# A change to a kernel

A Trainium2 kernel in raw Bass. Each change is traced through the code before it is run; then its result is given, and at the end why.

## The inputs

From the reference program:

~~~python
kernel_name = 'mk_gnn_resnorm_d4_gnn_r32_555e2f'
~~~

The reference program's inputs, by name, type and shape:

~~~text
x: float32 [3125, 64]
src: int32 [50000]
dst: int32 [50000]
edge_type_65: int32 [50000]
edge_weight: float32 [50000]
L0_gnn_W1: float32 [64, 64]
L0_gnn_a_src1: float32 [8, 8]
L0_gnn_a_dst1: float32 [8, 8]
L0_gnn_b1: float32 [64]
L0_gnn_W2: float32 [64, 64]
L0_gnn_a_src2: float32 [8, 8]
L0_gnn_a_dst2: float32 [8, 8]
L0_gnn_b2: float32 [64]
L0_gnn_W3: float32 [64, 64]
L0_gnn_a_src3: float32 [8, 8]
L0_gnn_a_dst3: float32 [8, 8]
L0_gnn_b3: float32 [64]
L1_gnn_W: float32 [2, 65, 64, 64]
L1_gnn_root: float32 [2, 64, 64]
L1_gnn_bias: float32 [2, 64]
L1_gnn_res_W: float32 [2, 64, 64]
L1_gnn_res_b: float32 [2, 64]
L2_gnn_eps: float32 [1]
L3_gnn_W1: float32 [64, 64]
L3_gnn_b1: float32 [64]
L3_gnn_gamma1: float32 [64]
L3_gnn_beta1: float32 [64]
L3_gnn_W2: float32 [64, 64]
L3_gnn_b2: float32 [64]
L3_gnn_gamma2: float32 [64]
L3_gnn_beta2: float32 [64]
~~~

## The kernel

This version passes the check below. Parts that the changes do not touch are left out, as marked.

~~~python
from contextlib import ExitStack, contextmanager
import concourse.bass as bass
from concourse import mybir
F32 = mybir.dt.float32
I32 = mybir.dt.int32
BF16 = mybir.dt.bfloat16
ALU = mybir.AluOpType
ACT = mybir.ActivationFunctionType
X = mybir.AxisListType.X
P = 128
NODES, D = 3125, 64
EDGES = 50000
HEADS, C = 8, 8
REL = 65
TILES = -(-NODES // P)
LAST = NODES - (TILES - 1) * P
CHUNKS = -(-EDGES // P)
EB = -(-CHUNKS // P)
STEPS = CHUNKS + TILES
HALF = 8
ITERS = STEPS // (2 * HALF)
KB = 16
KG = STEPS // KB
SL = KG * P
PITCH, PERBANK = 84, 6
BANKS = -(-TILES // PERBANK)
CW = REL + 2
# ... lines 28 to 32 left out
    def __init__(self, sem, base=0):
        self.sem, self.base = sem, base
    def wait(self, eng, count):
        eng.wait_ge(self.sem, count + self.base)
class Order:
    def __init__(self, eng, sem):
        self.eng, self.sem, self.total, self.loop_at = eng, sem, 0, None
    def done(self, ins):
        ins.then_inc(self.sem, 1)
        self.total += 1
    def wait(self):
        if self.loop_at is None:
            self.eng.wait_ge(self.sem, self.total)
        else:
            reg, first, per, base = self.loop_at
            self.eng.wait_ge(self.sem, reg * per + (self.total - first * per))
    def then(self, ins):
        self.done(ins)
        self.wait()
    @contextmanager
    def loop(self, reg, first, last, per):
        base = self.total
# ... lines 55 to 59 left out
def build(nc, a, out):
    with ExitStack() as ctx:
        def sb(name, shape, dt=F32):
            return ctx.enter_context(nc.sbuf_tensor(name, shape, dt))
        def sem(name):
            return ctx.enter_context(nc.semaphore(name))
        def dram(name, shape, dt=F32):
            return nc.dram_tensor(name, shape, dt).ap()
        arena = sb("arena", [P, 5 * SL])
        raw = arena[:, 0:4 * EB * P].bitcast(I32).rearrange("p (q b e) -> p q b e", q=4, b=EB)
        lists = arena[:, 4 * EB * P:8 * EB * P].rearrange("p (q b e) -> p q b e", q=4, b=EB)
        pick = arena[:, 8 * EB * P:8 * EB * P + EB * STEPS].rearrange("p (b s) -> p b s", b=EB)
        logit = arena[:, 0:SL].rearrange("p (s h) -> p s h", h=HEADS)
# ... lines 73 to 113 stand in the diff
        ends = sb("ends", [P, TILES - 1])
        joins = sb("joins", [P, SL + 1], BF16)
        in_first = sb("in_first", [P, SL], BF16)
        in_last = sb("in_last", [P, SL], BF16)
        rows = sb("rows", [1, 12, P])
        cols = sb("cols", [P, 2])
        wn = sb("wn", [D, D])
        vecs = sb("vecs", [P, 4, D])
# ... lines 122 to 127 stand in the diff
        gat_table = dram("gat_table", [TILES * P, D + HEADS])
# ... lines 129 to 134 stand in the diff
            k = min(PERBANK, TILES - b * PERBANK)
            v = m[:, b * 512:b * 512 + k * PITCH].rearrange("p (t c) -> p t c", c=PITCH)
            return v[:, :, col:col + n], slice(b * PERBANK, b * PERBANK + k)
        HV = 2 * ITERS
        shared = {}
        def signal(name, base=0):
            if name not in shared:
                shared[name] = sem(name)
            return Signal(shared[name], base)
        class Round:
            def __init__(self, n, name, kind, layer=0):
# ... lines 146 to 150 left out
                self.hot = signal("hot", HV * n)
                self.summed = signal("summed", HV * n)
                self.acc_read = signal("acc_read", n)
# ... lines 154 to 161 stand in the diff
                    self.back = [signal(f"back{q}", q2) for q in range(2)]
                    self.msgs = signal("msgs", HV * m)
                    self.acc_clear = signal("acc_clear", m)
# ... lines 165 to 194 left out
        const_ready, ends_counted, ends_summed = sem("const_ready"), sem("ends_counted"), sem("ends_summed")
# ... lines 196 to 208 left out
        def halves(eng, body, last=ITERS):
# ... lines 210 to 214 left out
        def tiles_by_two(eng, body):
            body(0, 0, True)
            body(1, 1, True)
# ... lines 218 to 224 stand in the diff
            sp.dma_start(x[:, 0:TILES - 1, :],
                         a["x"][0:(TILES - 1) * P, :].rearrange("(t p) f -> p t f", p=P)).then_inc(loaded, 16)
            sp.dma_start(x[0:LAST, TILES - 1, :], a["x"][(TILES - 1) * P:, :]).then_inc(loaded, 16)
# ... lines 228 to 237 left out
            for pj, r in gats:
                l = r.layer + 1
                if r.layer:
                    gats[r.layer - 1][1].finished.wait(sp, 1)
                sp.dma_start(wn[:], a[f"L0_gnn_W{l}"]).then_inc(pj.w.sem, 16)
                for k, n in enumerate((f"L0_gnn_a_src{l}", f"L0_gnn_a_dst{l}")):
# ... lines 244 to 250 stand in the diff
                      .then_inc(r.spilled[q].sem, 16)
                halves(sp, store)
                for q in range(2):
                    r.spilled[q].wait(sp, 16 * ITERS)
                r.taken.wait(sp, HV)
# ... lines 256 to 259 left out
                      .then_inc(r.back[q].sem, 16)
                halves(sp, load)
            for ex, r in rels:
# ... lines 263 to 278 stand in the diff
                tiles_by_two(sp, store)
            for r in (gin, wgin):
                r.table_ready.wait(sp, 1)
                sp.dma_start(x_table.rearrange("(t p) f -> p t f", p=P), x[:]).then_inc(r.table[0].sem, 16)
# ... lines 283 to 292 left out
            sp.wait_ge(out_written, 32)
        @block.gpsimd
        def _(pool):
# ... lines 296 to 302 stand in the diff
                    r.table[0].wait(pool, 16 * (TILES - TILES // 2))
                    r.table[1].wait(pool, 16 * (TILES // 2))
                else:
                    r.table[0].wait(pool, 16)
                def body(i, q, peeled):
                    r.staged.wait(pool, i * 2 + (q + 1))
                    pool.sem_inc(gather_begun, 1)
                    for k in range(HALF):
                        pool.indirect_dma_start(
                            out=ring[:, q, k, 0:width], out_offset=None, in_=table,
                            in_offset=bass.IndirectOffsetOnAxis(ap=idx_now[:, q, k:k + 1], axis=0),
                        ).then_inc(r.gathered[q].sem, 16)
# ... lines 315 to 322 left out
        def _(act):
            def stage_half(r, half, q):
                idx = rel_idx if r.kind == "rel" else src_idx
                act.copy(idx_now[:, q, :], idx[:, bass.ds(half * HALF, HALF)]).then_inc(r.staged.sem, 1)
# ... lines 327 to 332 left out
            def project(pj, src):
                pj.inp.wait(act, 1)
                def body(i, peeled):
                    if not peeled:
                        pj.tr.wait(act, i)
                    act.copy(xs[:], src[:, bass.ds(i * 5, 5), :]).then_inc(pj.xs.sem, 1)
                    pj.tr.wait(act, i + 1)
                    if not peeled:
                        pj.mm.wait(act, i)
                    act.copy(xT[:, 0:4, :], ps[0:D, 5, :].rearrange("p (a n) -> p a n", a=4))
                    act.copy(xT[:, 4, :], ps[0:D, 6, 0:P]).then_inc(pj.xT.sem, 1)
# ... lines 344 to 350 left out
            for g in range(KG):
                act.wait_ge(keys_T, g + 1)
                act.copy(logit_T[:, g * P:(g + 1) * P], ps[:, 5 + g % 2, 0:P]).then_inc(keys_out, 1)
            for g in range(KG):
                act.wait_ge(starts, g + 1)
                act.copy(first.rearrange("p (k g) -> p k g", g=KG)[:, :, g],
                         ps[:, 5 + g % 2, 0:P].rearrange("p (k h) -> p k h", h=HEADS)[:, :, 0]).then_inc(starts_out, 1)
            for pj, r in gats:
# ... lines 359 to 361 left out
                def body(i, q, peeled, ahead=True):
                    if ahead:
                        if not (peeled and q == 0):
# ... lines 365 to 376 stand in the diff
                for g in range(2 * KG):
                    dst = logit_T if g < KG else own_T
                    r.to_heads.wait(act, g + 1)
# ... lines 380 to 391 left out
            def stage_all(r):
                table_written(r)
                stage_half(r, 0, 0)
                def body(i, q, peeled):
                    if not (peeled and q == 0):
                        r.summed.wait(act, i * 2 + q)
                    stage_half(r, i * 2 + (q + 1), 1 - q)
                halves(act, body, ITERS - 1)
# ... lines 400 to 418 stand in the diff
            stage_all(gin)
            sqrt(3, small[:, 1, 0:TILES])
# ... lines 421 to 426 left out
        def _(pe):
            def project(pj):
                pj.w.wait(pe, 64)
                def body(i, peeled):
                    pj.xs.wait(pe, i + 1)
                    if not peeled:
                        pj.xT.wait(pe, i)
                        pe.sem_inc(tile_begun, 1)
                    for k in range(5):
                        ins = pe.transpose(ps[0:D, 5 + k // 4, (k % 4) * P:(k % 4 + 1) * P], xs[:, k, :], ident[:])
                    ins.then_inc(pj.tr.sem, 1)
                    pj.xT.wait(pe, i + 1)
                    if not peeled:
                        pj.out.wait(pe, i)
                    for k in range(5):
                        ins = pe.matmul(ps[:, 7, k * D:(k + 1) * D], xT[:, k, :], wn[:], start=True, stop=True)
                    ins.then_inc(pj.mm.sem, 1)
                body(0, True)
                with pe.Fori(1, 5) as i:
# ... lines 446 to 455 stand in the diff
            pe.wait_ge(picks_ready, 1)
            for q in range(4):
                for b in range(EB):
                    ins = pe.matmul(ps[:, q, 0:STEPS], lists[:, q, b, :], pick[:, b, :],
                                    start=b == 0, stop=b == EB - 1)
            ins.then_inc(picked, 1)
            pe.wait_ge(keys_ready, 1)
            for g in range(KG):
                if g >= 2:
                    pe.wait_ge(keys_out, g - 1)
                pe.transpose(ps[:, 5 + g % 2, 0:P], smax2[:, g * P:(g + 1) * P], ident[:]).then_inc(keys_T, 1)
            pe.wait_ge(keys_out, KG)
            pe.transpose(ps[0:1, 7, 0:P], logit_T[:, 0:1], ident[:])
            pe.transpose(ps[0:1, 7, P:2 * P], logit_T[:, SL - 1:SL], ident[:]).then_inc(key_rows, 1)
# ... lines 470 to 472 left out
            for g in range(KG):
                if g >= 2:
                    pe.wait_ge(starts_out, g - 1)
                pe.transpose(ps[:, 5 + g % 2, 0:P], own_T[:, g * P:(g + 1) * P], ident[:]).then_inc(starts, 1)
            for pj, r in gats:
                pe.wait_ge(starts_out, KG)
                project(pj)
                r.table_ready.wait(pe, 1)
                if r.layer == 0:
                    clear_sums()
# ... lines 483 to 509 stand in the diff
                    if g % KG == 0:
                        r.regrouped.wait(pe, 1 + g // KG)
                    if g >= 2:
                        r.to_heads_out.wait(pe, g - 1)
                    pe.transpose(ps[:, 5 + g % 2, 0:P], (smax if g < KG else smax2)[:, (g % KG) * P:(g % KG + 1) * P],
                                 ident[:]).then_inc(r.to_heads.sem, 1)
                r.scanned.wait(pe, 1)
                pe.transpose(ps[0:1, 7, 0:P], smax2[:, SL - 1:SL], ident[:])
                pe.transpose(ps[0:1, 7, P:2 * P], smax[:, 0:1], ident[:]).then_inc(r.ends_T.sem, 1)
# ... lines 519 to 522 left out
                for g in range(2 * KG):
                    if g % KG == 0:
                        r.exped.wait(pe, 1 + g // KG)
                    if g >= 2:
                        r.to_edges_out.wait(pe, g - 1)
                    pe.transpose(ps[:, 5 + g % 2, 0:P], (logit_T if g < KG else own_T)[:, (g % KG) * P:(g % KG + 1) * P],
                                 ident[:]).then_inc(r.to_edges.sem, 1)
                r.acc_clear.wait(pe, 1)
                clear_sums()
                def add(i, q, peeled):
                    at = places(i, q)
                    r.msgs.wait(pe, i * 2 + (q + 1))
                    for k in range(HALF):
                        ins = pe.matmul(flat[:, bass.ds(at[k], D + 2 * HEADS)], onehot[:, q, k, :], msg[:, q, k, :],
                                        start=False, stop=False, skip_group_check=True)
                    ins.then_inc(r.summed.sem, 1)
                halves(pe, add)
            def add_gathered(r, before):
                before.acc_read.wait(pe, 1)
                clear_sums()
                def add(i, q, peeled):
                    at = places(i, q)
                    r.hot.wait(pe, i * 2 + (q + 1))
                    r.gathered[q].wait(pe, i * (16 * HALF) + 16 * HALF)
                    for k in range(HALF):
                        ins = pe.matmul(flat[:, bass.ds(at[k], D)], onehot[:, q, k, :], ring[:, q, k, 0:D],
                                        start=False, stop=False, skip_group_check=True)
                    ins.then_inc(r.summed.sem, 1)
                halves(pe, add)
# ... lines 552 to 563 stand in the diff
                            ex.out_a.wait(pe, t * 4)
                        if n == 1 and not zeroth:
                            ex.out_v.wait(pe, t * 6)
                        if n == 7:
                            ex.out_v.wait(pe, t * 6 + 1)
# ... lines 569 to 576 stand in the diff
                add_gathered(r, before)
            add_gathered(gin, rels[1][1])
# ... lines 579 to 586 left out
        def _(v):
            own_order = Order(v, v_own)
            then, done, wait = own_order.then, own_order.done, own_order.wait
# ... lines 590 to 595 left out
            v.memset(zero[:], 0.0).then_inc(pads_set, 1)
            done(v.memset(ones[:], 1.0))
            done(v.memset(tile_of[:], 0.0))
            done(v.memset(joins[:, 0:1], -BIG))
            done(v.memset(joins[:, SL:SL + 1], -BIG))
            done(v.memset(rows[:], -BIG))
# ... lines 602 to 607 stand in the diff
            then(v.scalar_tensor_tensor(lists[:, 2], raw[:, 1], float(REL), raw[:, 2], ALU.mult, ALU.add))
            dsts = lists[:, 0].rearrange("p b e -> p (b e)")
            below = msg[:].rearrange("p a b c -> p (a b c)")[:, 0:EB * P]
            for t in range(TILES - 1):
                then(v.tensor_scalar(below, dsts, float((t + 1) * P), None, ALU.is_lt))
                then(v.tensor_reduce(ends[:, t:t + 1], below, X, ALU.add))
            v.sem_inc(ends_counted, 1)
            v.wait_ge(ends_summed, 1)
# ... lines 616 to 646 stand in the diff
            v.wait_ge(keys_out, KG)
            flags = smax
            for o, i0, i1 in ((joins[:, 1:SL], logit_T[:, 1:SL], logit_T[:, 0:SL - 1]),
# ... lines 650 to 653 left out
                else:
                    at = 0 if o.name == in_first[:].name else SL - 1
# ... lines 656 to 671 left out
            done(v.tensor_scalar(own_T, joins[:, 0:SL], -1.0, None, ALU.is_lt))
            v.wait_ge(start_col, 1)
# ... lines 674 to 683 stand in the diff
                                              ALU.is_equal, ALU.mult)
                return ins
            def project(pj, dst, bias=None):
                pj.w.wait(v, 64)
                def body(i):
                    pj.mm.wait(v, i + 1)
                    o = dst[:, bass.ds(i * 5, 5), :]
                    p = ps[:, 7, 0:5 * D].rearrange("p (a f) -> p a f", f=D)
                    if bias is None:
                        v.tensor_copy(o, p).then_inc(pj.out.sem, 1)
                    else:
                        v.tensor_tensor(o, p, bias.unsqueeze(1).broadcast_to([P, 5, D]), ALU.add).then_inc(pj.out.sem, 1)
# ... lines 696 to 698 left out
            def layernorm(n):
# ... lines 700 to 704 left out
                then(v.tensor_tensor(w2[:], cent, cent, ALU.mult))
                then(v.tensor_reduce(s[:, 1], w2[:], X, ALU.add))
                v.tensor_scalar(s[:, 1], s[:, 1], 1.0 / D, EPS, ALU.mult, ALU.add).then_inc(var_ready, 1)
# ... lines 708 to 713 stand in the diff
                    m, ts = of_bank(flat, b, 0, n)
                    done(v.tensor_copy(dst[:, ts, 0:n], m))
# ... lines 716 to 719 left out
            sm = [small[:, k, :].rearrange("p (t h) -> p t h", h=HEADS) for k in range(6)]
            for pj, r in gats:
                v.sem_inc(pj.inp.sem, 1)
                project(pj, h_of)
                for k, o in ((0, as_of), (1, sm[0])):
                    then(v.tensor_tensor(w1[:], h_of, vecs[:, k, :].unsqueeze(1).broadcast_to(wide), ALU.mult))
# ... lines 726 to 785 stand in the diff
                v.sem_inc(r.acc_clear.sem, 1)
                v.tensor_copy(apart(smax), logit.rearrange("p (k g) h -> p g k h", g=KG)).then_inc(r.regrouped.sem, 1)
                r.regrouped.wait(v, 1)
                v.tensor_copy(apart(smax2), own.rearrange("p (k g) h -> p g k h", g=KG)).then_inc(r.regrouped.sem, 1)
                r.to_heads_out.wait(v, 2 * KG)
# ... lines 791 to 806 left out
                v.tensor_tensor(logit_T, logit_T, smax, ALU.subtract).then_inc(r.less_max.sem, 1)
                v.tensor_tensor(own_T, own_T, smax, ALU.subtract).then_inc(r.less_max.sem, 1)
                r.to_edges_out.wait(v, 2 * KG)
                v.wait_ge(starts_out, KG)
                then(v.tensor_tensor(own, own, first[:].unsqueeze(2).broadcast_to([P, STEPS, HEADS]), ALU.mult))
                def weigh(i, q, peeled):
                    at = i * (2 * HALF) + q * HALF
# ... lines 814 to 819 left out
                    v.tensor_tensor(msg[:, q, :, 0:D].rearrange("p s (h c) -> p s h c", c=C),
                                    ring[:, q, :, 0:D].rearrange("p s (h c) -> p s h c", c=C),
                                    logit[:, bass.ds(at, HALF), :].unsqueeze(3).broadcast_to([P, HALF, HEADS, C]),
                                    ALU.mult).then_inc(r.msgs.sem, 1)
                halves(v, weigh)
                read_sums(r, u, D + 2 * HEADS)
                ex, exs = u[:, :, D:D + HEADS], u[:, :, D + HEADS:D + 2 * HEADS]
# ... lines 827 to 842 left out
            def sum_round(r, scale):
                def body(i, q, peeled):
                    at = i * (2 * HALF) + q * HALF
                    if not peeled:
                        r.summed.wait(v, i * 2 + (q - 1))
                    one_hots(at, q, scale).then_inc(r.hot.sem, 1)
# ... lines 849 to 856 stand in the diff
                        ex_.mm.wait(v, t * 9 + (n + 1))
                        v.tensor_copy(stage[:, slot, n * 512:(n + 1) * 512], ps[:, n % 7, :]).then_inc(ex_.out_v.sem, 1)
                    ex_.mm.wait(v, t * 9 + 9)
                    v.tensor_copy(stage[:, slot, 8 * 512:REL * D], ps[:, 1, 0:REL * D - 8 * 512]).then_inc(ex_.out_v.sem, 1)
                    v.tensor_copy(rr[:, bass.ds(t, 1), :].squeeze(1), ps[:, 1, REL * D - 8 * 512:CW * D - 8 * 512])\
# ... lines 862 to 868 stand in the diff
                then(v.tensor_tensor(w1[:], w1[:], bias(0), ALU.add))
                then(v.tensor_scalar(w2[:], w2[:], 0.0, None, ALU.max))
# ... lines 871 to 884 left out
            for l, pj in enumerate(bns):
                v.sem_inc(pj.inp.sem, 1)
                project(pj, w1, vecs[:, 0, :])
                every_tile = lambda m: m.unsqueeze(1).broadcast_to(wide)
                last = w1[:, TILES - 1, :]
# ... lines 890 to 931 left out
~~~

## The check

Each version is built for the chip and then run in the instruction-level simulator with its race detector on. The run must end, and the outputs must be finite and agree with the reference within bounds. A version can fail by a data race, a semaphore race, a deadlock, NaN or inf, wrong values, a read of memory that it has not written, or a refusal by the build. The simulator fills memory that was never written with NaN and refuses most reads of bytes that still belong to an earlier tile. The race detector takes semaphore waits and drains, with what follows from them, as order. Queue order serves between TensorE's matmuls and transposes, except in the row-tile case below; on another engine it does not order a compute instruction's write after an earlier compute instruction's read, whatever the distance. It also counts as data races, when nothing orders them, two engines on one PSUM bank and 32-partition quadrant, reads included; two matmuls from different row tiles of one tiling mode into one bank and quadrant; and two Pool instructions in which different Q7 cores both read or both write the same 16 partitions, the cores being counted from each operand's start partition. A wait on an engine's compute instruction covers its earlier compute instructions. Most reads of SBUF or PSUM bytes last written under another tensor's name are refused, padding included.

## Change 1, to the kernel above

~~~diff
--- before.py
+++ after.py
@@ -73,41 +73,48 @@
         own = arena[:, SL:2 * SL].rearrange("p (s h) -> p s h", h=HEADS)
         logit_T, own_T = arena[:, 2 * SL:3 * SL], arena[:, 3 * SL:4 * SL]
         smax, smax2 = arena[:, 4 * SL:5 * SL], arena[:, 0:SL]
-        rel_w = arena[0:D, 0:CW * D]
-        stage = arena[:, CW * D:3 * CW * D].rearrange("p (s c) -> p s c", s=2)
-        rr = arena[:, 3 * CW * D:3 * CW * D + TILES * 2 * D].rearrange("p (t c) -> p t c", t=TILES)
+        stage = arena[:, 0:2 * REL * D].rearrange("p (s c) -> p s c", s=2)
+        w_full = arena[:, 0:CW * D]
+        w_part = [arena[:, 2 * REL * D + n * CW * D // 2:2 * REL * D + (n + 1) * CW * D // 2].bitcast(BF16)
+                  for n in range(3)]
         ring = sb("ring", [P, 2, HALF, D + HEADS])
         onehot = sb("onehot", [P, 2, HALF, P])
-        onehot_T = sb("onehot_T", [P, 2, HALF, P])
+        onehot_h = sb("onehot_h", [P, 2, HALF, P], BF16)
+        onehot_T = sb("onehot_T", [P, 2, HALF, P], BF16)
         msg = sb("msg", [P, 2, HALF, D + 2 * HEADS])
-        relhot = sb("relhot", [P, 2, HALF, REL])
-        relsel = msg[:].rearrange("p a s c -> p (a s c)")[:, 0:HALF * REL].rearrange("p (s c) -> p s c", c=REL)
-        gz = sb("gz", [P, HALF, HEADS])
+        relhot = sb("relhot", [P, 2, HALF, REL], BF16)
+        relsel = msg[:].rearrange("p a s c -> p (a s c)")[:, 0:2 * HALF * REL].rearrange("p (a s c) -> p a s c", a=2, c=REL)
+        gz = sb("gz", [P, 2, HALF, HEADS])
         idx_now = sb("idx_now", [P, 2, HALF], I32)
-        nodeq = sb("nodeq", [P, BANKS * 512])
-        ht = sb("ht", [P, TILES, D + HEADS])
+        nodeq = sb("nodeq", [P, 3, BANKS * 512], BF16)
+        gat_nodes = sb("gat_nodes", [P, TILES * (2 * D + 3 * HEADS)])
+        ht = gat_nodes[:, 0:TILES * (D + HEADS)].rearrange("p (t c) -> p t c", t=TILES)
+        u = gat_nodes[:, TILES * (D + HEADS):].rearrange("p (t c) -> p t c", t=TILES)
+        x3 = gat_nodes[:, 0:TILES * 3 * D // 2].bitcast(BF16).rearrange(
+            "p (t c) -> p t c", t=TILES)
         x = sb("x", [P, TILES, D])
         y = sb("y", [P, TILES, D])
-        u = sb("u", [P, TILES, D + 2 * HEADS])
         w1 = sb("w1", [P, TILES, D])
         w2 = sb("w2", [P, TILES, D])
         small = sb("small", [P, 6, TILES * HEADS])
         iota = sb("iota", [P, P])
         ident = sb("ident", [P, P])
+        iota_h = sb("iota_h", [P, P], BF16)
+        ident_h = sb("ident_h", [P, P], BF16)
         ones = sb("ones", [P, P])
         iota_rel = sb("iota_rel", [P, REL])
-        iota_s = sb("iota_s", [P, STEPS])
+        iota_s = onehot[:].rearrange("p a s n -> p (a s n)")[:, 0:STEPS]
         part = sb("part", [P, 1])
-        zero = sb("zero", [1, 512])
+        zero = sb("zero", [1, P])
         node_of = sb("node_of", [P, STEPS])
-        key = sb("key", [P, STEPS])
+        key = msg[:].rearrange("p a s c -> p (a s c)")[:, EB * P:EB * P + STEPS]
         rel_of = sb("rel_of", [P, STEPS])
         weight = sb("weight", [P, STEPS])
         count = sb("count", [P, STEPS])
         first = sb("first", [P, STEPS])
         tile_of = sb("tile_of", [P, STEPS])
-        tmp_s = sb("tmp_s", [P, STEPS])
-        tmp_s2 = sb("tmp_s2", [P, STEPS])
+        tmp_s, tmp_s2 = (onehot_h[:].rearrange("p a s n -> p (a s n)").bitcast(F32)[:, n * STEPS:(n + 1) * STEPS]
+                         for n in range(2))
         src_idx = sb("src_idx", [P, STEPS], I32)
         rel_idx = sb("rel_idx", [P, STEPS], I32)
         place = sb("place", [1, STEPS], I32)
@@ -122,6 +129,8 @@
         eps1 = sb("eps1", [P, 1])
         xs = sb("xs", [P, 5, D])
         xT = sb("xT", [D, 5, P])
+        x3s = sb("x3s", [P, 3 * D], BF16)
+        x3T = sb("x3T", [P, 2, 2, P], BF16)
         st = sb("st", [P, 8, D])
         ps = ctx.enter_context(nc.psum_tensor("ps", [P, 8, 512], F32))
         flat = ps[:].rearrange("p b n -> p (b n)")
@@ -129,6 +138,10 @@
         x_table = dram("x_table", [TILES * P, D])
         rel_table = dram("rel_table", [TILES * P * REL, D])
         spill = dram("spill", [P, STEPS, D + HEADS])
+        rr = nodeq[:].rearrange("p a n -> p (a n)").bitcast(F32)[:, 0:TILES * 2 * D].rearrange(
+            "p (t c) -> p t c", t=TILES)
+        x3_ps = ps[:, 7, 0:P].bitcast(BF16).rearrange("p (a n) -> p a n", a=2)
+        turned_ps = ps[:, 5, :].bitcast(BF16).rearrange("p (k n) -> p k n", k=HALF)
         def per_head(ap):
             return ap.unsqueeze(3).broadcast_to([P, ap.shape[1], HEADS, C])
         def of_bank(m, b, col, n):
@@ -154,8 +167,8 @@
                 self.finished = signal("finished", n)
                 if kind == "gat":
                     m, q2 = layer, 16 * ITERS * layer
-                    self.turned = signal("turned", 2 * HV * m)
-                    self.turned_out = signal("turned_out", 2 * HV * m)
+                    self.turned = signal("turned", HV * m)
+                    self.turned_out = signal("turned_out", HV * m)
                     self.looked = signal("looked", HV * m)
                     self.taken = signal("taken", HV * m)
                     self.spilled = [signal(f"spilled{q}", q2) for q in range(2)]
@@ -218,7 +231,7 @@
             with eng.Fori(1, TILES // 2) as i:
                 body(i * 2, 0, False)
                 body(i * 2 + 1, 1, False)
-            body(TILES - 1, 0, False)
+            body(TILES - 1, 0, False, True)
         @block.sync
         def _(sp):
             sp.wait_ge(pads_set, 1)
@@ -244,7 +257,7 @@
                     sp.dma_start(vecs[:, k, :], every(a[n].rearrange("h c -> (h c)"))).then_inc(pj.w.sem, 16)
                 sp.dma_start(vecs[:, 2, :], every(a[f"L0_gnn_b{l}"])).then_inc(pj.w.sem, 16)
                 r.table_ready.wait(sp, 1)
-                sp.dma_start(gat_table.rearrange("(t p) f -> p t f", p=P), ht[:]).then_inc(r.table[0].sem, 16)
+                sp.dma_start(gat_table.rearrange("(t p) f -> p t f", p=P), ht).then_inc(r.table[0].sem, 16)
                 def store(i, q, peeled):
                     r.gathered[q].wait(sp, i * (16 * HALF) + 16 * HALF)
                     sp.dma_start(spill[:, bass.ds(i * 2 * HALF + q * HALF, HALF), :], ring[:, q])\
@@ -263,16 +276,16 @@
                 l = r.layer
                 prev = rels[0][1] if l else gats[2][1]
                 prev.finished.wait(sp, 1)
-                n = 13
-                for q in range(REL // n):
-                    sp.dma_start(rel_w[:, q * n * D:(q + 1) * n * D].rearrange("d (r k) -> d r k", k=D),
-                                 a["L1_gnn_W"][l, q * n:(q + 1) * n].rearrange("r d k -> d r k")).then_inc(ex.w.sem, 16)
-                sp.dma_start(rel_w[:, REL * D:(REL + 1) * D], a["L1_gnn_root"][l]).then_inc(ex.w.sem, 16)
-                sp.dma_start(rel_w[:, (REL + 1) * D:CW * D], a["L1_gnn_res_W"][l]).then_inc(ex.w.sem, 16)
+                for h in range(2):
+                    w = w_full[h * D:(h + 1) * D, :]
+                    sp.dma_start(w[:, 0:REL * D].rearrange("d (r k) -> d r k", k=D),
+                                 a["L1_gnn_W"][l].rearrange("r d k -> d r k")).then_inc(ex.w.sem, 16)
+                    sp.dma_start(w[:, REL * D:(REL + 1) * D], a["L1_gnn_root"][l]).then_inc(ex.w.sem, 16)
+                    sp.dma_start(w[:, (REL + 1) * D:CW * D], a["L1_gnn_res_W"][l]).then_inc(ex.w.sem, 16)
                 sp.dma_start(vecs[:, 0, :], every(a["L1_gnn_bias"][l])).then_inc(ex.w.sem, 16)
                 sp.dma_start(vecs[:, 1, :], every(a["L1_gnn_res_b"][l])).then_inc(ex.w.sem, 16)
                 by_node = rel_table.rearrange("(n r) k -> n (r k)", r=REL)
-                def store(t, slot, peeled):
+                def store(t, slot, peeled, last=False):
                     ex.out_v.wait(sp, t * 6 + 6)
                     ex.out_a.wait(sp, t * 4 + 4)
                     sp.dma_start(by_node[bass.ds(t * P, P), :], stage[:, slot, 0:REL * D]).then_inc(r.table[slot].sem, 16)
@@ -296,7 +309,7 @@
             ok = dict(allow_small_or_imprecise_dtypes=True)
             pool.iota(iota[:], pattern=[[1, P]], base=0, channel_multiplier=0, **ok).then_inc(const_ready, 1)
             pool.iota(iota_rel[:], pattern=[[1, REL]], base=0, channel_multiplier=0, **ok).then_inc(const_ready, 1)
-            pool.iota(iota_s[:], pattern=[[1, STEPS]], base=0, channel_multiplier=0, **ok).then_inc(const_ready, 1)
+            pool.iota(iota_s, pattern=[[1, STEPS]], base=0, channel_multiplier=0, **ok).then_inc(const_ready, 1)
             pool.iota(part[:], pattern=[[0, 1]], base=0, channel_multiplier=1, **ok).then_inc(const_ready, 1)
             def gather(r, table, width):
                 if r.kind == "rel":
@@ -365,12 +378,10 @@
                             r.taken.wait(act, i * 2 + q)
                             r.spilled[1 - q].wait(act, i * 16 + q * 16)
                         stage_half(r, i * 2 + (q + 1), 1 - q)
-                    for b in range(2):
-                        r.turned.wait(act, i * 4 + (2 * q + b + 1))
-                        if not peeled:
-                            r.looked.wait(act, i * 2 + (q - 1))
-                        act.copy(onehot_T[:, q, 4 * b:4 * b + 4, :],
-                                 ps[:, 5 + b, :].rearrange("p (a n) -> p a n", a=4)).then_inc(r.turned_out.sem, 1)
+                    r.turned.wait(act, i * 2 + (q + 1))
+                    if not peeled:
+                        r.looked.wait(act, i * 2 + (q - 1))
+                    act.copy(onehot_T[:, q], turned_ps).then_inc(r.turned_out.sem, 1)
                 halves(act, body, ITERS - 1)
                 body(ITERS - 1, 0, False)
                 body(ITERS - 1, 1, False, ahead=False)
@@ -400,19 +411,21 @@
                 body(ITERS - 1, 0, False)
             for ex, r in rels:
                 ex.inp.wait(act, 1)
-                def body(t, slot, peeled):
-                    if not (isinstance(t, int) and t == 0):
+                def next_tile(t, slot, zeroth=False):
+                    if not zeroth:
                         ex.tr.wait(act, t)
-                    act.copy(xs[:, 0, :], (y if r.layer else x)[:, bass.ds(t, 1), :].squeeze(1)).then_inc(ex.xs.sem, 1)
+                    act.copy(x3s[:], x3[:, bass.ds(t, 1), :].squeeze(1)).then_inc(ex.xs.sem, 1)
                     ex.tr.wait(act, t + 1)
-                    if not (isinstance(t, int) and t == 0):
-                        ex.mm.wait(act, t * 9)
-                    act.copy(xT[:, 0, :], ps[0:D, 7, 0:P]).then_inc(ex.xT.sem, 1)
+                    act.copy(x3T[:, slot], x3_ps).then_inc(ex.xT.sem, 1)
+                def body(t, slot, peeled, last=False):
                     if not peeled:
                         r.table[slot].wait(act, t * 8 - slot * 8)
                     for n in (1, 3, 5, 7):
                         ex.mm.wait(act, t * 9 + (n + 1))
                         act.copy(stage[:, slot, n * 512:(n + 1) * 512], ps[:, n % 7, :]).then_inc(ex.out_a.sem, 1)
+                        if n == 3 and not last:
+                            next_tile(t + 1, 1 - slot)
+                next_tile(0, 0, True)
                 tiles_by_two(act, body)
                 stage_all(r)
             sqrt(2, small[:, 1, 0:TILES])
@@ -446,10 +459,11 @@
                     body(i, False)
             def clear_sums():
                 for b in range(BANKS):
-                    pe.matmul(ps[:, b, :], zero[:, 0:P], zero[:], start=True, stop=False, skip_group_check=True)
+                    pe.matmul(ps[:, b, :], zero[:], zero[:].unsqueeze(1).broadcast_to([1, 4, P]), start=True, stop=False, skip_group_check=True)
             def places(i, q):
-                return [pe.value_load(place[0:1, bass.ds(i * (2 * HALF) + (q * HALF + k), 1)],
-                                      min_val=0, max_val=(BANKS - 1) * 512 + PITCH * PERBANK - 81) for k in range(HALF)]
+                return nc.values_load_multi_w_load_instructions(
+                    place[0:1, bass.ds(i * (2 * HALF) + q * HALF, HALF)], engines=(mybir.EngineType.PE,),
+                    min_val=0, max_val=(BANKS - 1) * 512 + (PERBANK - 1) * PITCH)[1]
             pe.wait_ge(ones_ready, 1)
             pe.wait_ge(ends_counted, 1)
             pe.matmul(ps[:, 7, 0:TILES - 1], ones[:], ends[:], start=True, stop=True).then_inc(ends_summed, 1)
@@ -483,27 +497,26 @@
                 def look(i, q, peeled):
                     at = places(i, q)
                     r.hot.wait(pe, i * 2 + (q + 1))
-                    for b in range(2):
-                        if not (peeled and q == 0):
-                            r.turned_out.wait(pe, i * 4 + (2 * q + b - 1))
-                        for k in range(4 * b, 4 * b + 4):
-                            ins = pe.transpose(ps[:, 5 + b, (k % 4) * P:(k % 4 + 1) * P], onehot[:, q, k, :], ident[:])
-                        ins.then_inc(r.turned.sem, 1)
+                    if not (peeled and q == 0):
+                        r.turned_out.wait(pe, i * 2 + q)
+                    for k in range(HALF):
+                        ins = pe.transpose(turned_ps[:, k, :], onehot_h[:, q, k, :], ident_h[:])
+                    ins.then_inc(r.turned.sem, 1)
                     if r.layer == 0:
                         for k in range(HALF):
-                            pe.matmul(flat[:, bass.ds(at[k], REL)], onehot[:, q, k, :], relhot[:, q, k, :],
+                            pe.matmul(flat[:, bass.ds(at[k], REL)], onehot_h[:, q, k, :], relhot[:, q, k, :],
                                       start=False, stop=False, skip_group_check=True)
                     if not peeled:
                         r.taken.wait(pe, i * 2 + (q - 1))
+                    r.turned_out.wait(pe, i * 2 + (q + 1))
                     for k in range(HALF):
-                        if k % 4 == 0:
-                            r.turned_out.wait(pe, i * 4 + (2 * q + k // 4 + 1))
                         if r.layer == 1:
                             n, o = 2 * HEADS + REL, ps[:, 2 * q + k // PERBANK, (k % PERBANK) * PITCH:]
                         else:
-                            n, o = 2 * HEADS, ps[:, 7, q * 256 + k * 2 * HEADS:]
-                        ins = pe.matmul(o[:, 0:n], onehot_T[:, q, k, :], nodeq[:, bass.ds(at[k], n)],
-                                        start=True, stop=True, skip_group_check=True)
+                            n, o = 2 * HEADS, ps[:, 6 + q, k * 2 * HEADS:]
+                        for m in range(3):
+                            ins = pe.matmul(o[:, 0:n], onehot_T[:, q, k, :], nodeq[:, m, bass.ds(at[k], n)],
+                                            start=m == 0, stop=m == 2, skip_group_check=True)
                     ins.then_inc(r.looked.sem, 1)
                 halves(pe, look)
                 for g in range(2 * KG):
@@ -552,12 +565,15 @@
             for ex, r in rels:
                 before = rels[0][1] if r.layer else gats[2][1]
                 before.acc_read.wait(pe, 1)
-                ex.w.wait(pe, 16 * (REL // 13 + 4))
-                def body(t, slot, peeled):
-                    zeroth = isinstance(t, int) and t == 0
+                ex.inp.wait(pe, 1)
+                def next_tile(t):
                     ex.xs.wait(pe, t + 1)
                     pe.sem_inc(tile_begun, 1)
-                    pe.transpose(ps[0:D, 7, 0:P], xs[:, 0, :], ident[:]).then_inc(ex.tr.sem, 1)
+                    pe.transpose(x3_ps[:, 0, :], x3s[:, 0:2 * D], ident_h[:])
+                    pe.transpose(x3_ps[:, 1, :], x3s[:, D:3 * D], ident_h[:]).then_inc(ex.tr.sem, 1)
+                next_tile(0)
+                def body(t, slot, peeled, last=False):
+                    zeroth = isinstance(t, int) and t == 0
                     ex.xT.wait(pe, t + 1)
                     for n in range(9):
                         if n == 0 and not zeroth:
@@ -569,8 +585,12 @@
                         if n == 8:
                             ex.out_a.wait(pe, t * 4 + 1)
                         m = min(512, CW * D - n * 512)
-                        pe.matmul(ps[:, n % 7, 0:m], xT[:, 0, :], rel_w[:, n * 512:n * 512 + m],
-                                  start=True, stop=True).then_inc(ex.mm.sem, 1)
+                        for k, turned in ((0, 0), (1, 0), (2, 1)):
+                            ins = pe.matmul(ps[:, n % 7, 0:m], x3T[:, slot, turned, :], w_part[k][:, n * 512:n * 512 + m],
+                                            start=k == 0, stop=k == 2)
+                        ins.then_inc(ex.mm.sem, 1)
+                        if n == 4 and not last:
+                            next_tile(t + 1)
                 tiles_by_two(pe, body)
                 ex.out_v.wait(pe, 6 * TILES)
                 ex.out_a.wait(pe, 4 * TILES)
@@ -602,6 +622,8 @@
             done(v.memset(nodeq[:], 0.0))
             v.wait_ge(const_ready, 4)
             then(v.tensor_scalar(ident[:], iota[:], part[:, 0:1], None, ALU.is_equal))
+            done(v.tensor_copy(iota_h[:], iota[:]))
+            then(v.tensor_copy(ident_h[:], ident[:]))
             v.memset(ends[:], 0.0).then_inc(ones_ready, 1)
             v.wait_ge(lists_loaded, 16 * 12)
             done(v.tensor_copy(lists[:, 0:2], raw[:, 0:2]))
@@ -616,31 +638,31 @@
             then(v.tensor_scalar(ends[:], ps[:, 7, 0:TILES - 1], 1.0 / P, CHUNKS - 0.5, ALU.mult, ALU.min))
             then(v.tensor_tensor(ends[:], ends[:], iota[:, 0:TILES - 1], ALU.add))
             for t in range(TILES - 1):
-                then(v.scalar_tensor_tensor(tile_of[:], iota_s[:], ends[:, t:t + 1], tile_of[:], ALU.is_gt, ALU.add))
-            then(v.tensor_scalar(tmp_s[:], tile_of[:], float(PITCH), None, ALU.mult))
+                then(v.scalar_tensor_tensor(tile_of[:], iota_s, ends[:, t:t + 1], tile_of[:], ALU.is_gt, ALU.add))
+            then(v.tensor_scalar(tmp_s, tile_of[:], float(PITCH), None, ALU.mult))
             for b in range(1, BANKS):
-                then(v.tensor_scalar(tmp_s2[:], tile_of[:], float(PERBANK * b), float(512 - PERBANK * PITCH),
+                then(v.tensor_scalar(tmp_s2, tile_of[:], float(PERBANK * b), float(512 - PERBANK * PITCH),
                                      ALU.is_ge, ALU.mult))
-                then(v.tensor_tensor(tmp_s[:], tmp_s[:], tmp_s2[:], ALU.add))
+                then(v.tensor_tensor(tmp_s, tmp_s, tmp_s2, ALU.add))
             then(v.tensor_copy(place[:], tmp_s[0:1, :]))
-            then(v.tensor_tensor(tmp_s2[:], iota_s[:], tile_of[:], ALU.subtract))
+            then(v.tensor_tensor(tmp_s2, iota_s, tile_of[:], ALU.subtract))
             for b in range(EB):
-                then(v.tensor_scalar(pick[:, b, :], tmp_s2[:], part[:, 0:1], float(b * P), ALU.subtract, ALU.is_equal))
+                then(v.tensor_scalar(pick[:, b, :], tmp_s2, part[:, 0:1], float(b * P), ALU.subtract, ALU.is_equal))
             v.sem_inc(picks_ready, 1)
             v.wait_ge(picked, 1)
             dst_ps, src_ps, rel_ps, w_ps = (ps[:, q, 0:STEPS] for q in range(4))
             then(v.scalar_tensor_tensor(node_of[:], tile_of[:], -float(P), dst_ps, ALU.mult, ALU.add))
-            then(v.tensor_scalar(tmp_s[:], node_of[:], 0.0, None, ALU.is_ge))
-            then(v.scalar_tensor_tensor(tmp_s2[:], node_of[:], float(P), tmp_s[:], ALU.is_lt, ALU.mult))
-            then(v.scalar_tensor_tensor(key[:], dst_ps, 1.0, tmp_s2[:], ALU.add, ALU.mult))
-            then(v.tensor_scalar(key[:], key[:], -1.0, None, ALU.add))
-            then(v.tensor_copy(tmp_s[:], src_ps))
-            done(v.scalar_tensor_tensor(rel_of[:], tmp_s[:], -float(REL), rel_ps, ALU.mult, ALU.add))
+            then(v.tensor_scalar(tmp_s, node_of[:], 0.0, None, ALU.is_ge))
+            then(v.scalar_tensor_tensor(tmp_s2, node_of[:], float(P), tmp_s, ALU.is_lt, ALU.mult))
+            then(v.scalar_tensor_tensor(key, dst_ps, 1.0, tmp_s2, ALU.add, ALU.mult))
+            then(v.tensor_scalar(key, key, -1.0, None, ALU.add))
+            then(v.tensor_copy(tmp_s, src_ps))
+            done(v.scalar_tensor_tensor(rel_of[:], tmp_s, -float(REL), rel_ps, ALU.mult, ALU.add))
             done(v.tensor_copy(src_idx[:], src_ps))
             done(v.tensor_copy(rel_idx[:], rel_ps))
             done(v.tensor_copy(weight[:], w_ps))
             apart = lambda m: m.rearrange("p (g k h) -> p g k h", k=KB, h=HEADS)
-            then(v.tensor_copy(apart(smax2), key[:].rearrange("p (k g) -> p g k", g=KG).unsqueeze(3)
+            then(v.tensor_copy(apart(smax2), key.rearrange("p (k g) -> p g k", g=KG).unsqueeze(3)
                                .broadcast_to([P, KG, KB, HEADS])))
             v.sem_inc(keys_ready, 1)
             v.sem_inc(edge_lists_ready, 1)
@@ -674,10 +696,12 @@
             wait()
             then(v.tensor_scalar(own_T[:, 0:1], ps[:, 7, 2 * P:2 * P + 1], -1.0, None, ALU.is_lt))
             v.sem_inc(starts_T, 1)
-            def one_hots(at, q, scale=None):
+            def one_hots(at, q, scale=None, half_width=False):
                 for k in range(HALF):
                     c = lambda m: m[:, bass.ds(at + k, 1)]
-                    if scale is None:
+                    if half_width:
+                        ins = v.tensor_scalar(onehot_h[:, q, k, :], iota_h[:], c(node_of), None, ALU.is_equal)
+                    elif scale is None:
                         ins = v.tensor_scalar(onehot[:, q, k, :], iota[:], c(node_of), None, ALU.is_equal)
                     else:
                         ins = v.tensor_scalar(onehot[:, q, k, :], iota[:], c(node_of), c(scale),
@@ -708,6 +732,17 @@
                 v.wait_ge(std_ready, n)
                 then(v.reciprocal(s[:, 2], s[:, 1]))
                 then(v.tensor_tensor(x[:], cent, s[:, 2].unsqueeze(2).broadcast_to(wide), ALU.mult))
+            def in_parts(m, col):
+                for k in range(3):
+                    for b in range(BANKS):
+                        o, ts = of_bank(nodeq[:, k], b, col, m.shape[2])
+                        done(v.tensor_copy(o, m[:, ts, :]))
+                    wait()
+                    if k < 2:
+                        for b in range(BANKS):
+                            o, ts = of_bank(nodeq[:, k], b, col, m.shape[2])
+                            done(v.tensor_tensor(m[:, ts, :], m[:, ts, :], o, ALU.subtract))
+                        wait()
             def read_sums(r, dst, n):
                 r.summed.wait(v, HV)
                 for b in range(BANKS):
@@ -726,60 +761,63 @@
                     then(v.tensor_reduce(o, w1[:].rearrange("p t (h c) -> p t h c", c=C), X, ALU.add))
                 then(v.tensor_tensor(sm[1], as_of, sm[0], ALU.add))
                 then(v.scalar_tensor_tensor(sm[2], sm[1], 0.2, sm[1], ALU.mult, ALU.max))
-                for b in range(BANKS):
-                    m, ts = of_bank(nodeq, b, 0, HEADS)
-                    done(v.tensor_copy(m, sm[0][:, ts, :]))
-                    m, ts = of_bank(nodeq, b, HEADS, HEADS)
-                    done(v.tensor_copy(m, sm[2][:, ts, :]))
-                wait()
+                done(v.tensor_copy(w1[:, :, 0:HEADS], sm[0]))
+                then(v.tensor_copy(w1[:, :, HEADS:2 * HEADS], sm[2]))
+                in_parts(w1[:, :, 0:2 * HEADS], 0)
                 v.sem_inc(r.table_ready.sem, 1)
-                per = 4 if r.layer != 1 else 9
-                def take(i, q, peeled):
-                    at = i * (2 * HALF) + q * HALF
-                    if not peeled:
-                        r.looked.wait(v, i * 2 + (q - 1))
-                    ins = one_hots(at, q)
+                def mark(half, q, free):
+                    at = half * HALF
+                    if free is not None:
+                        r.looked.wait(v, free)
+                    ins = one_hots(at, q, half_width=True)
                     if r.layer < 2:
                         done(ins)
                         ins = v.tensor_tensor(relhot[:, q], rel_of[:, bass.ds(at, HALF)].unsqueeze(2).broadcast_to([P, HALF, REL]),
                                               iota_rel[:].unsqueeze(1).broadcast_to([P, HALF, REL]), ALU.is_equal)
                     ins.then_inc(r.hot.sem, 1)
+                def take(i, q):
+                    at = i * (2 * HALF) + q * HALF
                     r.looked.wait(v, i * 2 + (q + 1))
                     r.gathered[q].wait(v, i * (16 * HALF) + 16 * HALF)
                     if r.layer == 1:
                         pieces = [(k, min(PERBANK, HALF - k), ps[:, 2 * q + k // PERBANK, 0:PERBANK * PITCH]
                                    .rearrange("p (s c) -> p s c", c=PITCH)) for k in range(0, HALF, PERBANK)]
                     else:
-                        pieces = [(0, HALF, ps[:, 7, q * 256:q * 256 + HALF * 2 * HEADS]
+                        pieces = [(0, HALF, ps[:, 6 + q, 0:HALF * 2 * HEADS]
                                    .rearrange("p (s c) -> p s c", c=2 * HEADS))]
                     for k, n, g in pieces:
                         s = bass.ds(at + k, n)
-                        done(v.tensor_tensor(gz[:, k:k + n], ring[:, q, k:k + n, D:D + HEADS], g[:, 0:n, 0:HEADS], ALU.add))
+                        done(v.tensor_tensor(gz[:, q, k:k + n], ring[:, q, k:k + n, D:D + HEADS], g[:, 0:n, 0:HEADS], ALU.add))
                         if r.layer == 1:
                             r.hot.wait(v, i * 2 + (q + 1))
-                            done(v.tensor_tensor(relsel[:, k:k + n], relhot[:, q, k:k + n],
+                            done(v.tensor_tensor(relsel[:, q, k:k + n], relhot[:, q, k:k + n],
                                                  g[:, 0:n, 2 * HEADS:2 * HEADS + REL], ALU.mult))
                             wait()
-                            done(v.tensor_reduce(count[:, s], relsel[:, k:k + n], X, ALU.add))
+                            done(v.tensor_reduce(count[:, s], relsel[:, q, k:k + n], X, ALU.add))
                         wait()
-                        done(v.scalar_tensor_tensor(logit[:, s, :], gz[:, k:k + n], 0.2, gz[:, k:k + n], ALU.mult, ALU.max))
+                        done(v.scalar_tensor_tensor(logit[:, s, :], gz[:, q, k:k + n], 0.2, gz[:, q, k:k + n], ALU.mult, ALU.max))
                         ins = v.tensor_copy(own[:, s, :], g[:, 0:n, HEADS:2 * HEADS])
                         if k + n < HALF:
                             done(ins)
                         else:
                             ins.then_inc(r.taken.sem, 1)
                 per_half = {0: 3, 1: 1 + 4 * 2 + 1, 2: 2}[r.layer]
-                take(0, 0, True)
-                take(0, 1, True)
+                mark(0, 0, None)
+                mark(1, 1, None)
+                take(0, 0)
                 with v.Fori(1, ITERS) as i, own_order.loop(i, 1, ITERS, 2 * per_half):
-                    take(i, 0, False)
-                    take(i, 1, False)
+                    mark(i * 2, 0, i * 2 - 1)
+                    take(i - 1, 1)
+                    mark(i * 2 + 1, 1, i * 2)
+                    take(i, 0)
+                take(ITERS - 1, 1)
                 wait()
                 if r.layer == 0:
                     for b in range(BANKS):
                         m, ts = of_bank(flat, b, 0, REL)
-                        done(v.tensor_copy(of_bank(nodeq, b, 2 * HEADS, REL)[0], m))
+                        done(v.tensor_copy(u[:, ts, 0:REL], m))
                     wait()
+                    in_parts(u[:, :, 0:REL], 2 * HEADS)
                 if r.layer == 1:
                     then(v.tensor_scalar(count[:], count[:], 1.0, None, ALU.max))
                     then(v.reciprocal(count[:], count[:]))
@@ -849,8 +887,19 @@
                 halves(v, body)
                 read_sums(r, u, D)
             for ex_, r in rels:
+                xin, mid, high, low = (y if r.layer else x)[:], x3[:, :, 0:D], x3[:, :, D:2 * D], x3[:, :, 2 * D:]
+                then(v.tensor_copy(high, xin))
+                then(v.tensor_tensor(w1[:], xin, high, ALU.subtract))
+                then(v.tensor_copy(mid, w1[:]))
+                then(v.tensor_tensor(low, w1[:], mid, ALU.subtract))
+                ex_.w.wait(v, 16 * 8)
+                then(v.tensor_copy(w_part[0], w_full))
+                then(v.tensor_tensor(w_full, w_full, w_part[0], ALU.subtract))
+                then(v.tensor_copy(w_part[1], w_full))
+                then(v.tensor_tensor(w_part[2][0:D], w_full[0:D], w_part[1][0:D], ALU.subtract))
+                then(v.tensor_copy(w_part[2][D:P], w_part[0][D:P]))
                 v.sem_inc(ex_.inp.sem, 1)
-                def body(t, slot, peeled):
+                def body(t, slot, peeled, last=False):
                     if not peeled:
                         r.table[slot].wait(v, t * 8 - slot * 8)
                     for n in (0, 2, 4, 6):
@@ -862,7 +911,6 @@
                      .then_inc(ex_.out_v.sem, 1)
                 tiles_by_two(v, body)
                 sum_round(r, count)
-                ex_.w.wait(v, 16 * (REL // 13 + 4))
                 bias = lambda k: vecs[:, k, :].unsqueeze(1).broadcast_to(wide)
                 then(v.tensor_tensor(w1[:], u[:, :, 0:D], rr[:, :, 0:D], ALU.add))
                 done(v.tensor_tensor(w2[:], rr[:, :, D:2 * D], bias(1), ALU.add))
~~~

### Trace

1. Hunks, in order.
- Arena: `stage`, `w_full` and `w_part` replace `rel_w`. New bf16 `onehot_h`, `onehot_T`, `relhot`; three-part `nodeq`; `gat_nodes` holds `ht`, `u`, `x3`. `iota_s`, `key`, `tmp_s` and `tmp_s2` become aliases; `zero` shrinks; `rr` moves into `nodeq`.
- New `x3s`, `x3T`, `x3_ps` (bank 7), `turned_ps` (bank 5).
- `turned` and `turned_out` bases are halved; `tiles_by_two` passes `last`.
- SP: weights are loaded into both partition halves by 6 DMAs plus 2 for `vecs`.
- ACT: one turned copy per half; rel `next_tile` runs one tile ahead.
- PE: broadcast `zero`, a multi-load in `places`, bf16 look with three matmuls, and three matmuls per rel chunk.
- V: bf16 constants, `half_width`, `in_parts`, `mark`/`take` pipelining, weight splitting, and an early `ex_.w` wait.

2. Sizes. STEPS=416, ITERS=26, SL=3328, so the arena has 16640 floats. `stage` is 0:8320, and the parts take 3*2144, ending at 14752. `x3` takes 25*96=2400 floats of 3800. `rr` takes 3200 of the 3840 floats in `nodeq`. `tmp_s` and `tmp_s2` take 832 of 1024 in `onehot_h`; `key` ends at 928 of 1280 in `msg`, above `below` at 0:512; `relsel` is 1040 of 1280. SBUF change in bytes: nodeq +5120, relhot -2080, gz +256, bf16 constants +512, x3s and x3T +1408, iota_s -1664, zero -1536, key -1664, tmps -3328, with onehot_T and onehot_h cancelling: -2976. Space closes.

3. Do the aliases collide? `iota_s` sits in `onehot`, which is first overwritten by the f32 one-hots long after `tmp_s2 = iota_s - tile_of`, which is waited. The last `tmp_s` read is the `done(...)` for `rel_of`; the `then` on `smax2` follows before any `mark`. `key` is consumed by that same `then`. `x3` overlaps `u` at 1800:2400. `u` is rewritten by `read_sums` only after `r.summed`, behind the PE transposes that needed ACT's `x3s` copies. The `ht` DMA precedes the gathers, whose completion V has waited for. Owners keep one name each. Closed.

4. Operand rules. Transposes have bf16 input and output, and 8*128*2 bytes is exactly 2 KiB, one bank. The Trainium skill's PSUM page says transposes write the input dtype uncast, pairing two-byte slots into words; each 128-wide run is even and aligned. They also clear the bank's written bits. Does that hurt a sum? Banks 5 and 7 hold no open accumulation then; the layer-0 counts are in banks 0-4. VectorE writes no bf16 into PSUM. The matmuls pair bf16 with bf16. `zero` viewed as [1,4,128] gives 512 columns. Closed.

5. Look places. Tile 24 gives 24*84+4*8=2048. The new bound is 2048+420=2468, and 2468+81=2549 stays within 2560. Eight values come from one [1,8] slice, as the eight loads did; the loader's internals are not printed.

6. Look banks. Layers 0 and 2 write `ps[:, 6 + q, ...]`; layer 1 writes banks 0-3; ACT reads bank 5. Could PE overwrite what V still reads? At i=1, q=0 PE waits `taken` 1, which is take(0,0). At q=1 it waits 2. At i=25, q=1 it waits 50, which is take(24,1). Each is the last reader of its banks. Bank 5 waits `turned_out` 2i+q, the previous half's copy. The three-matmul groups finish one k before the next `start`, so clearing bits across the bank loses nothing: data stay and no earlier group adds again.

7. Look cycle. V issues mark0, mark1, take0, then for i=1 mark2 (looked 1), take1, mark3 (looked 2), take2. PE half 0 needs hot 1 and turned_out 1; ACT half 0 needs turned 1. ACT half 1 needs taken 1, hence take0, which needs looked 1 and gathered half 0. PE half 2 needs hot 3, and mark2 needs only looked 1. Generally take h-1 sits behind mark h, which needs looked h-1, and ACT half h needs taken h. Nothing points forward. At the end ACT half 51 stages nothing and take(25,1) follows the loop. `turned` totals 52 per layer, matching base `HV * m`. Closed.

8. Reuse in look. `onehot_h[0]` at mark(2i) follows looked 2i-1, half 2i-2 with q=0; the layer-0 relation matmuls precede that increment. `onehot_T[q]` waits looked 2i+q-1, half h-2. In layer 1 V itself reads `relhot[q]`; that read is `done` and `wait()`ed inside the same take, before the mark that rewrites it. `gz[q]` and `relsel[q]` have a final reader that is only `done`, but the other slot's take has a `wait()` over the total before this slot is rewritten.

9. Order counts. Layer 0 has mark 1 plus take 2, so 3. Layer 1 has mark 1, two pieces at 4, and one `own`, so 10. Layer 2 has mark 0 plus 2. The loop body holds two marks and two takes, 2*per_half, although its halves straddle iterations; the wait expression uses the running total, so the offset carries.

10. Split values. `in_parts` makes three bf16 residues, with waits between copy and in-place subtract, and `look` adds all three. Counts go through `u` width 80, REL 65, into columns 16:81; `nodeq` was memset, so gaps are zero. The last take waited looked 52 before that write.

11. Rel product. `x3s` is mid, high, low. The first transpose puts mid and high in the two partition halves, the second high and low. Matmul 0 gives (mid+high)*W0, matmul 1 (mid+high)*W1. Matmul 2 gives high*W2 on 0:D and low*W0 on D:P, since `w_part[2][D:P]` copies `w_part[0]`. The weights were loaded in both halves. About 24 bits survive.

12. Rel pipeline. t=0: `next_tile(0)` gives xs 1, tr 1, xT 1. ACT copies n=1 and 3, then tile 1 needs tr 1, raises xs to 2 and waits tr 2; PE raises that after n=4. PE's xs wait needs only mm 4 on ACT's side. Middle t=12: xs 14, tr 14. `last` at t=24 stops both sides, total 25. `x3T[:, 1 - slot]` was last read by tile t-1, and ACT has waited mm t*9+4. Bank 7 is rewritten after xs t+2, which covers ACT's earlier read. Chunks use banks 0-6 only. No cycle or conflict.

13. Weights. Does `stage` trample `w_full`? Both ACT and PE wait `ex.inp`, raised after all splitting `then`s; V's stage writes follow too. The layer-1 reload waits `prev.finished`, behind gathers that waited for every store. SP issues 6+2 DMAs, 128, matching `16 * 8`; the base of `ex.w` is in left-out lines, so a layer offset cannot be read there. The `vecs` loads are inside that wait. `rr` reuses `nodeq` only after the last gat.

14. Nothing failing is found. The riskiest new access is the rewriting of `onehot_h` and `relhot` by the advanced `mark`; `r.looked.wait(v, free)` closes it against PE, and `wait()` within `take` closes it against V. Residual doubt lies in the unprinted `ex.w` base and the multi-load helper. The forecast is a pass.

Verdict before the run: it passes the check (chance of passing: 79 in 100).

### Result

The version passed the check.

## Why change 1 passed

A near version failed with a data race:

~~~text
PsumBankConflict: PSUM bank conflict (core 0): PE WRITE(ps) and the earlier DVE READ(ps) both use PSUM bank 7, partitions 0-31, and nothing orders them: the earlier instruction is DVE instruction #793 and engine PE is only synchronized with DVE instructions through #790.
Prior Instruction I-11246 : DVE TensorCopy out=[dt.float32@arena_set:R[DVE_tmp_11251][[16640, 128], [1, 64]]] in=[dt.float32@ps_set+3592:[[4096, 128], [16, 8], [1, 8]]]  update:S[taken]++1
[cut]
~~~

From that version to this one (the hunks that bear on the fault; one other is left out):

~~~diff
--- before.py
+++ after.py
@@ -142,6 +142,5 @@
             "p (t c) -> p t c", t=TILES)
         x3_ps = ps[:, 7, 0:P].bitcast(BF16).rearrange("p (a n) -> p a n", a=2)
-        def turned_ps(q):
-            return ps[:, 5 + q, :].bitcast(BF16).rearrange("p (k n) -> p k n", k=HALF)
+        turned_ps = ps[:, 5, :].bitcast(BF16).rearrange("p (k n) -> p k n", k=HALF)
         def per_head(ap):
             return ap.unsqueeze(3).broadcast_to([P, ap.shape[1], HEADS, C])
@@ -383,5 +382,5 @@
                     if not peeled:
                         r.looked.wait(act, i * 2 + (q - 1))
-                    act.copy(onehot_T[:, q], turned_ps(q)).then_inc(r.turned_out.sem, 1)
+                    act.copy(onehot_T[:, q], turned_ps).then_inc(r.turned_out.sem, 1)
                 halves(act, body, ITERS - 1)
                 body(ITERS - 1, 0, False)
@@ -499,8 +498,8 @@
                     at = places(i, q)
                     r.hot.wait(pe, i * 2 + (q + 1))
-                    if not peeled:
-                        r.turned_out.wait(pe, i * 2 + (q - 1))
+                    if not (peeled and q == 0):
+                        r.turned_out.wait(pe, i * 2 + q)
                     for k in range(HALF):
-                        ins = pe.transpose(turned_ps(q)[:, k, :], onehot_h[:, q, k, :], ident_h[:])
+                        ins = pe.transpose(turned_ps[:, k, :], onehot_h[:, q, k, :], ident_h[:])
                     ins.then_inc(r.turned.sem, 1)
                     if r.layer == 0:
@@ -515,5 +514,5 @@
                             n, o = 2 * HEADS + REL, ps[:, 2 * q + k // PERBANK, (k % PERBANK) * PITCH:]
                         else:
-                            n, o = 2 * HEADS, ps[:, 7, q * 256 + k * 2 * HEADS:]
+                            n, o = 2 * HEADS, ps[:, 6 + q, k * 2 * HEADS:]
                         for m in range(3):
                             ins = pe.matmul(o[:, 0:n], onehot_T[:, q, k, :], nodeq[:, m, bass.ds(at[k], n)],
@@ -785,17 +784,17 @@
                                    .rearrange("p (s c) -> p s c", c=PITCH)) for k in range(0, HALF, PERBANK)]
                     else:
-                        pieces = [(0, HALF, ps[:, 7, q * 256:q * 256 + HALF * 2 * HEADS]
+                        pieces = [(0, HALF, ps[:, 6 + q, 0:HALF * 2 * HEADS]
                                    .rearrange("p (s c) -> p s c", c=2 * HEADS))]
                     for k, n, g in pieces:
                         s = bass.ds(at + k, n)
-                        done(v.tensor_tensor(gz[:, k:k + n], ring[:, q, k:k + n, D:D + HEADS], g[:, 0:n, 0:HEADS], ALU.add))
+                        done(v.tensor_tensor(gz[:, q, k:k + n], ring[:, q, k:k + n, D:D + HEADS], g[:, 0:n, 0:HEADS], ALU.add))
                         if r.layer == 1:
                             r.hot.wait(v, i * 2 + (q + 1))
-                            done(v.tensor_tensor(relsel[:, k:k + n], relhot[:, q, k:k + n],
+                            done(v.tensor_tensor(relsel[:, q, k:k + n], relhot[:, q, k:k + n],
                                                  g[:, 0:n, 2 * HEADS:2 * HEADS + REL], ALU.mult))
                             wait()
-                            done(v.tensor_reduce(count[:, s], relsel[:, k:k + n], X, ALU.add))
+                            done(v.tensor_reduce(count[:, s], relsel[:, q, k:k + n], X, ALU.add))
                         wait()
-                        done(v.scalar_tensor_tensor(logit[:, s, :], gz[:, k:k + n], 0.2, gz[:, k:k + n], ALU.mult, ALU.max))
+                        done(v.scalar_tensor_tensor(logit[:, s, :], gz[:, q, k:k + n], 0.2, gz[:, q, k:k + n], ALU.mult, ALU.max))
                         ins = v.tensor_copy(own[:, s, :], g[:, 0:n, HEADS:2 * HEADS])
                         if k + n < HALF:
~~~

Advancing `mark` takes `take` of half h-1 out of what `hot` covers, and PE's own `taken` wait before half h's lookup writes covers only through half h-2; up to half 50 ACT's `taken` wait, passed on by `turned_out`, still covers it, but ACT runs the last half with `ahead=False` and skips that wait, so there `take` of half h-1 may still be reading PSUM. In layers 0 and 2 the near version put both halves in `ps[:, 7, q * 256 + ...]`, different columns of one bank. Its message names that pair: a PE write against the DVE TensorCopy that updates `taken`, its input at offset 3592 = 7*512 + 8, the `own` copy of q=0.

Here the target is `ps[:, 6 + q, k * 2 * HEADS:]`, so half h shares a bank only with half h-2, which `r.taken.wait(pe, i * 2 + (q - 1))` covers. Layer 1 already uses banks 2q and 2q+1.

Bank 6 became free because `turned_ps` now stays in bank 5 for both halves; its transposes must follow the previous half's copy, which `r.turned_out.wait(pe, i * 2 + q)` asks for and which PE's wait before the previous half's lookups already covers. The rule, two engines on one bank and quadrant whatever the columns, is in the message, the check and the Trainium skill's PSUM page.

`gz` and `relsel` also gained a slot each; the message shows nothing about them.

On a chip. No chip run of this version is shown, and a pass in the simulator leaves that open.

The trace in hindsight. The forecast was right. Step 6 decided it: with banks 6 and 7 split by q, "Each is the last reader of its banks".

Step 2's "-2976" recounts: `ident_h` and `iota_h` add 512; `ht` and `u`, 7200 + 8000 bytes, become `gat_nodes`, 15200, so that is neutral; nodeq 15360-10240 is +5120, and `relhot` 2080-4160 is -2080. `onehot_T` -2048*2 and `onehot_h` +4096 cancel, and x3s 384 + x3T 1024 is 1408. The sum is 5120-2080+256+512+1408-1664-1536-1664-3328 = -2976, so the figure stands.

Step 8 is false in one detail: the last reader of `relsel[q]`, the `tensor_reduce`, is not only `done`. The `wait()` before the `scalar_tensor_tensor` covers it within the same take, so the step's conclusion holds.

Steps 5 and 13 left the loader's internals and the `ex.w` base open; the pass settles both for the simulator.

To carry over. When a consumer is software-pipelined one half later, recheck which half each PSUM release wait covers, and where it no longer covers the previous half, extend the wait or put the two halves in different banks: two engines on separate columns of one bank and quadrant still conflict when nothing orders them.
